# A change to a kernel

A Trainium2 kernel in raw Bass. Each change is traced through the code before it is run; then its result is given, and at the end why.

## The inputs

The reference program's inputs, by name, type and shape:

~~~text
x: float32 [8, 256, 256]
ctx_1024: float32 [8, 256, 256]
L0_attn_Wqkv: float32 [768, 256]
L0_attn_bqkv: float32 [768]
L0_attn_Wo: float32 [256, 256]
L0_attn_bo: float32 [256]
L0_xattn_Wq: float32 [256, 256]
L0_xattn_bq: float32 [256]
L0_xattn_Wk: float32 [256, 256]
L0_xattn_bk: float32 [256]
L0_xattn_Wv: float32 [256, 256]
L0_xattn_bv: float32 [256]
L0_xattn_gamma: float32 [256]
L0_xattn_beta: float32 [256]
L0_ffn_w_router: float32 [256, 8]
L0_ffn_wi: float32 [8, 256, 1024]
L0_ffn_wo: float32 [8, 1024, 256]
~~~

## The kernel

This version passes the check below. Parts that the changes do not touch are left out, as marked.

~~~python
from contextlib import ExitStack
import concourse.bass as bass
from concourse import mybir
F32 = mybir.dt.float32
BF16 = mybir.dt.bfloat16
U32 = mybir.dt.uint32
ALU = mybir.AluOpType
ACT = mybir.ActivationFunctionType
AX = mybir.AxisListType.X
P = 128
B, T, D = 8, 256, 256
H, HD, WIN = 16, 16, 64
C = D // P
STEP_B = 2
ST = STEP_B * T
STEPS = B // STEP_B
TT = ST // P
QT = T // P
NT = B * QT
G = H // 4
# ... lines 21 to 25 left out
E, TOPK, CAP, F = 8, 2, 160, 1024
GROUPS = 2
GT = NT // GROUPS
SLOTS = GROUPS * CAP
FC = F // P
FULL = SLOTS // P
REST = SLOTS - FULL * P
# ... lines 33 to 64 stand in the diff
    return WORK_JOBS[seg[0] + seg[1] if seg[0] == "Y1" else seg[0]]
XB = 6
# ... lines 67 to 74 left out
class WorkTurns:
    def __init__(self):
        self.local = {}
        self.total = {}
# ... lines 79 to 85 stand in the diff
                    self.local[(name, seg, j)] = (b, count[b])
                    count[b] += 1
# ... lines 88 to 90 left out
        name, it = phase
# ... lines 92 to 97 left out
def wait(eng, sem, value):
    if not isinstance(value, int) or value > 0:
        eng.wait_ge(sem, value)
def attention_and_experts(nc: bass.Bass, a, out):
    turns = WorkTurns()
    with ExitStack() as ctx:
        def sb(name, shape, dt=F32):
            return ctx.enter_context(nc.sbuf_tensor(name, shape, dt))
        def sem(name):
            return ctx.enter_context(nc.semaphore(name))
# ... lines 108 to 110 left out
        pv = ctx.enter_context(nc.psum_tensor("pv", [P, 512], F32))
# ... lines 112 to 118 left out
        wqkvT = sb("wqkvT", [P, C, 3 * D])
        woT = sb("woT", [P, C, D])
        wc = {n: sb(f"w{n}_c", [P, C, D]) for n in "qkv"}
        bias_rows = sb("bias_rows", [4 * C, P])
        bias = sb("bias", [P, 2, 2 * C])
# ... lines 124 to 128 left out
        xres = sb("xres", [P, NT, D])
        xin = sb("xin", [P, TT, D])
        ctxin = sb("ctxin", [P, TT, D])
        xb = sb("xb", [P, TT, D])
        xT = sb("xT", [P, C, ST])
        fq = {"s": sb("fq_s", [P, C, ST]), "c": sb("fq_c", [P, C, ST])}
# ... lines 135 to 141 stand in the diff
        for i, key in enumerate(("sq", "sk", "cq", "ck")):
            stack[key] = arena[:, i * ARENA_U:(i + 1) * ARENA_U].bitcast(BF16).rearrange("p (h t) -> p h t", h=H)
# ... lines 144 to 152 left out
        ynT = sb("ynT", [P, C, T])
# ... lines 154 to 157 left out
        lnv = sb("lnv", [P, QT])
        newton = sb("newton", [P, QT])
# ... lines 160 to 166 stand in the diff
        onesb = sb("onesb", [P, P], BF16)
# ... lines 168 to 182 stand in the diff
        put = sb("put", [P, GROUPS * TOPK * GT], U32)
# ... lines 184 to 191 left out
        assert at <= 4 * ARENA_U
# ... lines 193 to 199 stand in the diff
        y_dram = nc.dram_tensor("expert_y", [E * SLOTS + 1, D], F32).ap()
        cleared = sem("cleared"); zeros_ready = sem("zeros_ready"); routed = sem("routed")
        diff_ready = sem("diff_ready"); expd_ready = sem("expd_ready"); choice_ready = sem("choice_ready")
        counted = sem("counted"); put_done = sem("put_done"); got_sem = [sem(f"got{i}") for i in range(NT // QT)]
# ... lines 204 to 208 left out
        out_ready = sem("out_ready"); out_stored = [sem(f"out_stored{i}") for i in range(2)]
        w_in = sem("w_in"); w_in2 = sem("w_in2"); x_in = sem("x_in"); ctx_in = sem("ctx_in")
# ... lines 211 to 213 left out
        nat_full = [sem(f"nat_full{i}") for i in range(2)]
        nat_free = [sem(f"nat_free{i}") for i in range(2)]
        byk_full = [sem(f"byk_full{i}") for i in range(2)]
        pv_full = sem("pv_full")
# ... lines 218 to 224 stand in the diff
        m_stored = sem("m_stored"); m_rows = sem("m_rows")
        exp_ready = sem("exp_ready")
        x1_ready = sem("x1_ready"); x2_ready = sem("x2_ready")
        x2_free = sem("x2_free")
        var_ready = sem("var_ready"); rstd_ready = sem("rstd_ready"); lnv_ready = sem("lnv_ready")
        dve_seq = sem("dve_seq"); pool_seq = sem("pool_seq")
# ... lines 231 to 253 stand in the diff
                eng.wait_ge(work_free[b], n + 1)
# ... lines 255 to 265 left out
        def _(sp):
# ... lines 267 to 276 left out
            for dst, src in ((bv["s"], a["L0_attn_bqkv"][2 * D:3 * D]), (bv["c"], a["L0_xattn_bv"]), (bo, a["L0_attn_bo"]),
                             (gamma, a["L0_xattn_gamma"]), (beta, a["L0_xattn_beta"])):
                sp.dma_start(dst[:, :], src.partition_broadcast(P)).then_inc(w_in, 16)
            for i in range(1, STEPS):
                sp.dma_start(xres[:, i * TT:(i + 1) * TT, :], x_v[:, i * TT:(i + 1) * TT, :]).then_inc(x_in, 16)
            for n in "qkv":
# ... lines 283 to 325 stand in the diff
                wait(sp, m_rows, were_loaded)
# ... lines 327 to 334 stand in the diff
                sp.dma_start(wi[i], wi_v[:, bass.ds(e, 1), :, :].rearrange("p e c f -> p (e c) f")).then_inc(wi_in[i], 16)
                sp.dma_start(wo[i], wo_v[:, bass.ds(e, 1), :, :].rearrange("p e c f -> p (e c) f")).then_inc(wo_in[i], 16)
# ... lines 337 to 366 left out
        def _(pe):
            def work_job(phase, seg, j, emit):
                b, n = turns.at(phase, seg, j)
                wait(pe, work_free[b], n)
                emit(work[b]).then_inc(work_full[b], 1)
            def transposes(bank, srcs):
                for i, src in enumerate(srcs):
                    last = nc.tensor.transpose(bank[:, i * P:(i + 1) * P], src, ident[:, :])
                return last
            def by_feature(bank, w, m):
                for c in range(C):
                    last = nc.tensor.matmul(bank[:, :], w[:, c, m * P:(m + 1) * P], xT[:, c, :], start=(c == 0), stop=(c == C - 1))
                return last
            def by_token(bank, w, t0):
                for t in range(2):
                    for c in range(C):
                        last = nc.tensor.matmul(bank[:, t * D:(t + 1) * D], xT[:, c, (t0 + t) * P:(t0 + t + 1) * P], w[:, c, :],
                                                start=(c == 0), stop=(c == C - 1))
                return last
            def chunks_in(phase, seg, src):
                for c in range(C):
                    work_job(phase, seg, c, lambda bank: transposes(bank, [src[:, t, c * P:(c + 1) * P] for t in range(TT)]))
            pe.wait_ge(consts, 1)
            pe.wait_ge(w_in, 16 * W_LOADS)
            for m in range(8):
# ... lines 392 to 412 stand in the diff
                    pe.wait_ge(w_in2, 16 * 4)
                chunks_in(ph, seg, ctxin)
                emptied(pe, ph, seg, 0, 1)
                for m in range(C):
                    work_job(ph, seg, C + m, lambda bank: by_feature(bank, wc["k"], m))
# ... lines 418 to 429 stand in the diff
                w = mask.shape[2]
                for i, (lhsT, rhs) in enumerate(pairs):
                    last = nc.tensor.matmul(bank[:, i * w:(i + 1) * w], lhsT, rhs, start=False, stop=(i == len(pairs) - 1))
# ... lines 433 to 440 stand in the diff
                k1 = t0 + T - mq1[layer].shape[2]
                banks = [(mq0[layer], range(4 * g, 4 * g + 4), t0, t0)]
                banks += [(mq1[layer], range(4 * g + 2 * n, 4 * g + 2 * n + 2), t0 + P, k1) for n in range(2)]
                for i, (mask, heads, q0, k0) in enumerate(banks):
                    job = 3 * g + i
# ... lines 446 to 448 left out
            def M(ph, seg, step, layer, b):
                pe.wait_ge(mp_ready, unit(step, layer, b) + 1)
                def rows(bank):
                    o = bank[:, :].bitcast(BF16)
                    for t in range(QT):
                        last = nc.tensor.transpose(o[:, t * P:(t + 1) * P], mp[:, t, :], identb[:, :])
# ... lines 455 to 466 stand in the diff
                        cols, src = ((0, KEYS0[layer]), (0, KEYS0[layer])) if kt == 0 else ((P, T), (256, 384))
                        last = nc.tensor.matmul(pv[32 * j:32 * j + 32, cols[0]:cols[1]], vone[layer][:, b * QT + kt, h, :],
                                                probs[:, g % 2, j, src[0]:src[1]], start=(kt == 0), stop=(kt == QT - 1),
                                                skip_group_check=True)
                last.then_inc(pv_full, 1)
            def T_(ph, seg, step, layer, b, g):
                q, k = stack[layer + "q"], stack[layer + "k"]
# ... lines 474 to 487 stand in the diff
                    product_v(ph, step, U, layer, b, g - 1)
                if g == G - 1:
# ... lines 490 to 496 stand in the diff
                    work_job(ph, seg, QT, lambda bank: transposes(
                        bank, [fq["c"][:, c, b * T + t * P:b * T + (t + 1) * P] for t in range(QT) for c in range(C)]))
            def Y2(ph, seg, step, layer, b):
# ... lines 500 to 504 left out
                def project(bank):
                    for t in range(QT):
                        for c in range(C):
                            last = nc.tensor.matmul(bank[:, t * D:(t + 1) * D], ynT[:, c, t * P:(t + 1) * P], woT[:, c, :],
                                                    start=(c == 0), stop=(c == C - 1))
                    return last
                work_job(ph, seg, 0, project)
            def R(ph, seg, step, layer, b):
# ... lines 513 to 516 left out
                def router(bank):
                    for t in range(QT):
                        for c in range(C):
                            last = nc.tensor.matmul(bank[:, t * 8:(t + 1) * 8], x2T[:, c, t * P:(t + 1) * P], wr[:, c, :],
                                                    start=(c == 0), stop=(c == C - 1))
# ... lines 522 to 536 stand in the diff
                wait(pe, ex_free[b], n)
                emit(banks8[b]).then_inc(ex_full[b], 1)
# ... lines 539 to 541 left out
                    def emit(bank):
                        for t in range(FULL + 1):
                            n = P if t < FULL else REST
                            mm = nc.tensor.transpose(bank[:, t * P:t * P + n], xe[i][0:n, t, c * P:(c + 1) * P], ident[0:n, 0:n])
                        return mm
# ... lines 547 to 550 left out
                    def emit(bank):
                        for c in range(C):
                            mm = nc.tensor.matmul(bank[:, 0:SLOTS], wi[i][:, c, f * P:(f + 1) * P], xeT[i][:, c, :],
                                                  start=(c == 0), stop=(c == C - 1))
                        return mm
# ... lines 556 to 561 left out
                    def emit(bank):
                        for f in range(FC):
                            mm = nc.tensor.matmul(bank[:, 0:D], hT[i][:, f, t * P:(t + 1) * P], wo[i][:, f, :],
                                                  start=(f == 0), stop=(f == FC - 1))
                        return mm
# ... lines 567 to 586 left out
        def _(act):
            nc.scalar.preload_act_table_set("natural_log_exp_and_others")
            def take(phase, seg, j, emit):
                b, n = turns.at(phase, seg, j)
                act.wait_ge(work_full[b], n + 1)
                return emit(work[b]).then_inc(work_free[b], 1)
            def copy_out(phase, seg, j, dst, cols=512):
                take(phase, seg, j, lambda bank: nc.scalar.activation(dst, bank[:, 0:cols] if dst.ndim == 2 else
                     bank[:, 0:cols].rearrange("p (a b) -> p a b", a=dst.shape[1]), ACT.Copy))
            def xT_out(ph, seg):
                for c in range(C):
                    copy_out(ph, seg, c, xT[:, c, :])
            def f_out(phase, seg, j, dst, part, func, bias, scale):
                def emit(bank):
                    nc.scalar.activation(dst, bank[:, :], func, bias=bias, scale=scale)
                    return nc.scalar.activation(part, bank[:, :], func, bias=bias, scale=scale)
                take(phase, seg, j, emit)
# ... lines 604 to 643 stand in the diff
                    if i < 2:
# ... lines 645 to 652 left out
            def rstd_of(number):
                act.wait_ge(var_ready, number + 1)
# ... lines 655 to 671 stand in the diff
                b, n = expert_turn(job, it)
                act.wait_ge(ex_full[b], n + 1)
                emit(banks8[b]).then_inc(ex_free[b], 1)
# ... lines 675 to 692 left out
        def _(dve):
# ... lines 694 to 702 left out
            def split23(dst, f, rest, last_sem, before):
                wait(dve, last_sem, before)
                link(V.tensor_tensor(rest, f, dst[0], ALU.subtract))
                link(V.tensor_copy(dst[1], rest))
                V.tensor_tensor(dst[2], rest, dst[1], ALU.subtract).then_inc(last_sem, 1)
            bk, n = turns.at(("pro", 0), ("W",), 8)
            dve.wait_ge(work_full[bk], n + 1)
            by_col = work[bk][:, 0:4 * C].rearrange("p (l m) -> p l m", l=2)
# ... lines 711 to 723 stand in the diff
                    v = vone[layer][:, 2 * n:2 * n + 2, :, 0:HD]
# ... lines 725 to 728 left out
                    else:
# ... lines 730 to 742 stand in the diff
                    job = 3 * g + i
                    bank = nat[job % 2]
                    dve.wait_ge(nat_full[job % 2], U * 6 + job // 2 + 1)
# ... lines 746 to 751 left out
                    V.tensor_reduce(dst, src, AX, ALU.max, negate=True).then_inc(nat_free[job % 2], 1)
                if g == G - 1:
                    for n in range(2):
                        dve.wait_ge(nat_free[n], (U + 1) * 6)
# ... lines 756 to 768 stand in the diff
                link(V.tensor_scalar(newton[:, :], newton[:, :], -0.5, 1.5, ALU.mult, ALU.add))
# ... lines 770 to 773 left out
            def Y1(ph, seg, step, layer, b):
# ... lines 775 to 785 left out
                dve.wait_ge(work_full[bk], n + 1)
# ... lines 787 to 798 stand in the diff
                dve.wait_ge(xb_ready, step + 1)
# ... lines 800 to 812 stand in the diff
            link(i)
            V.tensor_tensor(diff[:, :, :], top[:, :, :], top[:, :, 0:1].broadcast_to([P, NT, 8]), ALU.subtract).then_inc(diff_ready, 1)
# ... lines 815 to 861 left out
            for n in range(NT // QT):
                dve.wait_ge(got_sem[n], QT * TOPK * 16)
                wait(dve, out_ready, n)
                for k in range(TOPK):
                    for t in range(QT):
                        tile = n * QT + t
                        i = V.scalar_tensor_tensor(out=r[:, t, :], in0=got[:, tile * TOPK + k, :], scalar=gates[:, tile, k:k + 1],
# ... lines 869 to 875 stand in the diff
            seq = [0]
            def link(ins):
# ... lines 878 to 919 left out
            g_.memset(goes_on[:, :].rearrange("p (a b) -> p a b", b=TOPK * GT)[:, :, 0:1], 0.0).then_inc(zeros_ready, 1)
            pool.wait_ge(zeros_ready, 1)
# ... lines 922 to 960 stand in the diff
            for tile in range(NT):
# ... lines 962 to 991 left out
~~~

## The check

Each version is built for the chip and then run in the instruction-level simulator with its race detector on. The run must end, and the outputs must be finite and agree with the reference within bounds. A version can fail by a data race, a semaphore race, a deadlock, NaN or inf, wrong values, a read of memory that it has not written, or a refusal by the build. The simulator fills memory that was never written with NaN and refuses most reads of bytes that still belong to an earlier tile. The race detector takes semaphore waits and drains, with what follows from them, as order. Queue order serves between TensorE's matmuls and transposes, except in the row-tile case below; on another engine it does not order a compute instruction's write after an earlier compute instruction's read, whatever the distance. It also counts as data races, when nothing orders them, two engines on one PSUM bank and 32-partition quadrant, reads included; two matmuls from different row tiles of one tiling mode into one bank and quadrant; and two Pool instructions in which different Q7 cores both read or both write the same 16 partitions, the cores being counted from each operand's start partition. A wait on an engine's compute instruction covers its earlier compute instructions. Most reads of SBUF or PSUM bytes last written under another tensor's name are refused, padding included.

## Change 1, to the kernel above

~~~diff
--- before.py
+++ after.py
@@ -33,32 +33,23 @@
 BAD = 4096.0
 NEG = -3.0e38
 EPS = 1e-5
-PROLOGUE = (
-    [("SF",)] + [("N", "s", 0, g) for g in range(G)] + [("CK",), ("M", "s", 0)]
-    + [("N", "s", 1, 0), ("N", "s", 1, 1), ("T", "s", 0, 0), ("N", "s", 1, 2), ("T", "s", 0, 1), ("N", "s", 1, 3)]
-    + [("T", "s", 0, 2), ("M", "s", 1), ("T", "s", 0, 3), ("Y1", "s", 0), ("T", "s", 1, 0), ("Y2", "s", 0)]
-    + [("T", "s", 1, 1), ("Y3", "s", 0), ("T", "s", 1, 2), ("T", "s", 1, 3), ("Y1", "s", 1), ("CV",), ("Y2", "s", 1)]
-    + [("Y3", "s", 1), ("CQ",)]
+BODY = (
+    [("N", "s", 1, 0), ("N", "s", 1, 1), ("T", "s", 0, 0), ("N", "s", 1, 2), ("T", "s", 0, 1), ("N", "s", 1, 3)]
+    + [("T", "s", 0, 2), ("M", "s", 1), ("T", "s", 0, 3), ("T", "s", 1, 0), ("Y1", "s", 0), ("T", "s", 1, 1)]
+    + [("Y2", "s", 0), ("T", "s", 1, 2), ("Y3", "s", 0), ("L3", "s", 0), ("T", "s", 1, 3), ("CQ", "c", 0), ("Y1", "s", 1)]
+    + [("SX",), ("Y2", "s", 1), ("SQ",), ("Y3", "s", 1), ("SK",), ("L3", "s", 1), ("SV",), ("CQ", "c", 1), ("XB",)]
+    + [("N", "c", 0, g) for g in range(G)] + [("N", "c", 1, 0), ("M", "c", 0), ("N", "c", 1, 1), ("N", "c", 1, 2)]
+    + [("T", "c", 0, 0), ("N", "c", 1, 3), ("T", "c", 0, 1), ("N", "s", 0, 0), ("M", "c", 1), ("T", "c", 0, 2)]
+    + [("N", "s", 0, 1), ("T", "c", 0, 3), ("T", "c", 1, 0), ("Y1", "c", 0), ("N", "s", 0, 2), ("T", "c", 1, 1)]
+    + [("L1", "c", 0), ("N", "s", 0, 3), ("T", "c", 1, 2), ("L2", "c", 0), ("M", "s", 0), ("T", "c", 1, 3)]
+    + [("CK",), ("Y1", "c", 1), ("R", "c", 0), ("L1", "c", 1), ("CV",), ("L2", "c", 1), ("R", "c", 1)]
 )
-LOOP = (
-    [("SF",)] + [("N", "c", 0, g) for g in range(G)] + [("N", "c", 1, 0), ("M", "c", 0)]
-    + [("N", "c", 1, g) for g in range(1, G)] + [("T", "c", 0, 0), ("M", "c", 1), ("T", "c", 0, 1)]
-    + [("T", "c", 0, 2), ("T", "c", 0, 3), ("Y1", "c", 0)]
-    + [("N", "s", 0, 0), ("N", "s", 0, 1), ("T", "c", 1, 0), ("N", "s", 0, 2), ("T", "c", 1, 1), ("N", "s", 0, 3)]
-    + [("R", "c", 0), ("T", "c", 1, 2), ("M", "s", 0), ("T", "c", 1, 3), ("Y1", "c", 1)]
-    + [("N", "s", 1, 0), ("N", "s", 1, 1), ("T", "s", 0, 0), ("N", "s", 1, 2), ("T", "s", 0, 1), ("N", "s", 1, 3)]
-    + [("R", "c", 1), ("T", "s", 0, 2), ("M", "s", 1), ("T", "s", 0, 3), ("Y1", "s", 0), ("T", "s", 1, 0), ("Y2", "s", 0)]
-    + [("T", "s", 1, 1), ("Y3", "s", 0), ("T", "s", 1, 2), ("T", "s", 1, 3), ("Y1", "s", 1), ("CK",), ("Y2", "s", 1)]
-    + [("CV",), ("Y3", "s", 1), ("CQ",)]
-)
-EPILOGUE = (
-    [("N", "c", 0, g) for g in range(G)] + [("N", "c", 1, 0), ("M", "c", 0)]
-    + [("N", "c", 1, g) for g in range(1, G)] + [("T", "c", 0, 0), ("M", "c", 1), ("T", "c", 0, 1)]
-    + [("T", "c", 0, 2), ("T", "c", 0, 3), ("Y1", "c", 0)]
-    + [("T", "c", 1, 0), ("T", "c", 1, 1), ("R", "c", 0), ("T", "c", 1, 2), ("T", "c", 1, 3), ("Y1", "c", 1)]
-    + [("R", "c", 1)]
-)
-WORK_JOBS = {"SF": 8, "CK": 4, "CV": 2, "CQ": 4, "M": 1, "Y1s": 2, "Y1c": 3, "Y2": 1, "Y3": 1, "R": 2, "W": 9}
+def for_next(seg):
+    return seg[0] in ("SX", "SQ", "SK", "SV", "XB", "CK", "CV") or seg[0:3] in (("N", "s", 0), ("M", "s", 0))
+PROLOGUE = [("SX",), ("SQ",), ("SK",), ("SV",), ("XB",), ("CK",), ("CV",)] + [("N", "s", 0, g) for g in range(G)] + [("M", "s", 0)]
+LOOP = BODY
+EPILOGUE = [seg for seg in BODY if not for_next(seg)]
+WORK_JOBS = {"SX": 2, "SQ": 2, "SK": 2, "SV": 2, "CK": 4, "CV": 2, "CQ": 2, "M": 1, "Y1s": 2, "Y1c": 3, "Y2": 1, "Y3": 1, "R": 2, "W": 9}
 WB = 2
 W_LOADS = 10
 def jobs_of(seg):
@@ -79,7 +70,7 @@
         for name, plan in (("pro", [("W",)] + PROLOGUE), ("loop", LOOP), ("epi", EPILOGUE)):
             n, count = 0, [0] * WB
             for seg in plan:
-                if seg[0] in ("N", "T"):
+                if seg[0] in ("N", "T", "XB", "L1", "L2", "L3"):
                     continue
                 for j in range(jobs_of(seg)):
                     b = n % WB
@@ -135,7 +126,8 @@
         fk = sb("fk", [P, C, ST])
         resq = sb("resq", [P, ST])
         resk = sb("resk", [P, ST])
-        parts = {"q": sb("parts_q", [P, C, 3, ST], BF16), "k": sb("parts_k", [P, C, 3, ST], BF16)}
+        parts = {k: sb(f"parts_{k}", [P, C, 3, ST], BF16) for k in ("sq", "cq", "k")}
+        parts["sk"] = parts["ck"] = parts["k"]
         arena = sb("arena", [P, 4 * H * ST // 2])
         ARENA_U = H * ST // 2
         stack = {}
@@ -160,7 +152,7 @@
         eps = sb("eps", [P, 1])
         x1 = sb("x1", [P, TT, D])
         x2 = sb("x2", [P, QT, D])
-        x2T = sb("x2T", [P, C, T])
+        x2T = ynT
         logits = sb("logits", [P, NT, E])
         iota_e = sb("iota_e", [P, E])
         tri = sb("tri", [P, P], BF16)
@@ -168,15 +160,13 @@
         NM = GROUPS * E * TOPK * GT
         goes_on = sb("goes_on", [P, NM])
         gbase = sb("gbase", [P, GROUPS, TOPK * GT])
-        top = sb("top", [P, NT, 8])
-        topi = sb("topi", [P, NT, 8], U32)
-        diff = sb("diff", [P, NT, 8])
-        expd = sb("expd", [P, NT, 8])
+        top, topi, diff, expd = (fk[:, 0, i * NT * 8:(i + 1) * NT * 8].rearrange("p (t e) -> p t e", e=8) for i in range(4))
+        topi = topi.bitcast(U32)
         esum = sb("esum", [P, NT])
         gates = sb("gates", [P, NT, TOPK])
         idxf = sb("idxf", [P, NT, TOPK])
         choice = sb("choice", [P, NM], BF16)
-        before = sb("before", [P, NM])
+        before = fk[:, 1, 0:NM]
         pos = sb("pos", [P, GROUPS, TOPK * GT])
         slot = sb("slot", [P, GROUPS, TOPK * GT])
         late = sb("late", [P, GROUPS, TOPK * GT])
@@ -193,7 +183,7 @@
         YE = FULL * D + P
         ye = [xb[:, :, :].rearrange("p a b -> p (a b)")[:, 0:YE], ctxin[:, :, :].rearrange("p a b -> p (a b)")[:, 0:YE]]
         got = arena[:, 0:NT * TOPK * D].rearrange("p (n d) -> p n d", d=D)
-        zeros = sb("zeros", [P, D])
+        zeros = sb("zeros", [P, D // 2])
         part_dram = {k: nc.dram_tensor(f"part_{k}", [D, 3, ST], BF16).ap() for k in ("sq", "sk", "cq", "ck")}
         m_dram = nc.dram_tensor("m_rows", [MR, H, T], BF16).ap()
         x_dram = nc.dram_tensor("expert_x", [E * SLOTS, D], F32).ap()
@@ -218,7 +208,8 @@
         yT_ready = sem("yT_ready")
         xin_ready = sem("xin_ready"); xb_ready = sem("xb_ready")
         split = {"q": sem("split_q"), "k": sem("split_k")}
-        stored = {"q": sem("stored_q"), "k": sem("stored_k")}
+        stored = {k: sem(f"stored_{k}") for k in ("sq", "cq", "k")}
+        stored["sk"] = stored["ck"] = stored["k"]
         stacked = {k: sem(f"stacked_{k}") for k in ("sq", "sk", "cq", "ck")}
         v_ready = sem("v_ready")
         mp_ready = sem("mp_ready")
@@ -231,23 +222,29 @@
         done = sem("done")
         def unit(step, layer, b):
             return step * 4 + (b if layer == "s" else 2 + b)
+        EXP0, PV0, YT0 = 2, 2, 1
+        def q_splits(step, layer, b=0):
+            if layer == "s":
+                return 0 if isinstance(step, int) else (step * 3 - 1) * C
+            return (step * 3 + 1 + (b if isinstance(step, int) else 2 * b)) * C
+        def k_splits(step, layer):
+            return (step * 2 + (0 if layer == "s" else 1)) * C
         def norms_before(step, layer, b):
             return step * 6 + (b if layer == "s" else 2 + 2 * b)
         def walk(handlers, fori):
-            def run(plan, phase, s_step, c_step):
+            def run(plan, phase, step, following):
                 for seg in plan:
                     f = handlers.get(seg[0])
                     if f is not None:
-                        step = c_step if len(seg) > 1 and seg[1] == "c" else s_step
-                        f(phase, seg, step, *seg[1:])
-            run(PROLOGUE, ("pro", 0), 0, 0)
+                        f(phase, seg, following if for_next(seg) else step, *seg[1:])
+            run(PROLOGUE, ("pro", 0), None, 0)
             with fori(0, STEPS - 1) as it:
                 if "begin" in handlers:
                     handlers["begin"]()
-                run(LOOP, ("loop", it), it + 1, it)
+                run(LOOP, ("loop", it), it, it + 1)
             if "begin" in handlers:
                 handlers["begin"]()
-            run(EPILOGUE, ("epi", 0), STEPS, STEPS - 1)
+            run(EPILOGUE, ("epi", 0), STEPS - 1, None)
         def emptied(eng, phase, seg, *jobs):
             for j in jobs:
                 b, n = turns.at(phase, seg, j)
@@ -283,43 +280,48 @@
                 sp.dma_start(wc[n][:, :, :], a[f"L0_xattn_W{n}"].rearrange("(c p) n -> p c n", p=P)).then_inc(w_in2, 16)
             sp.dma_start(wr[:, :, :], a["L0_ffn_w_router"].rearrange("(c p) e -> p c e", p=P)).then_inc(w_in2, 16)
             sp.wait_ge(zeros_ready, 1)
-            sp.dma_start(x_dram.rearrange("(n p) d -> p n d", p=P),
-                         zeros[:, :].unsqueeze(1).broadcast_to([P, E * SLOTS // P, D])).then_inc(cleared, 16)
-            sp.dma_start(y_dram[E * SLOTS:E * SLOTS + 1, :], zeros[0:1, :]).then_inc(cleared, 16)
+            sp.dma_start(x_dram.rearrange("(p n) (a d) -> p (n a) d", p=P, a=2),
+                         zeros[:, :].unsqueeze(1).broadcast_to([P, E * SLOTS // P * 2, D // 2])).then_inc(cleared, 16)
+            sp.dma_start(y_dram[E * SLOTS:E * SLOTS + 1, :].rearrange("o (a d) -> o a d", a=2),
+                         zeros[0:1, :].unsqueeze(1).broadcast_to([1, 2, D // 2])).then_inc(cleared, 16)
             ctx_v = a["ctx_1024"].rearrange("b (t p) d -> p (b t) d", p=P)
             part_v = {k: v.rearrange("(h r) s t -> r s h t", r=HD) for k, v in part_dram.items()}
             def held(*values):
                 for v in values:
-                    if not isinstance(v, int):
+                    if v is not None and not isinstance(v, int):
                         sp.compute_val(v)
                 return values
-            def stack_side(layer, side, step, waits):
+            def stack_side(layer, side, step, n_split, n_loads, tokens, free):
                 key = layer + side
-                n_before = step * 2 + (0 if layer == "s" else 1)
-                was_loaded, is_split, is_stored = held(step * (6 * 16), (n_before + 1) * C, (n_before + 1) * 16)
-                waits = [(s, held(v)[0]) for s, v in waits]
-                sp.wait_ge(split[side], is_split)
-                wait(sp, stacked[key], was_loaded)
-                sp.dma_start(part_dram[key].rearrange("(c p) s t -> p c s t", p=P), parts[side][:, :, :, :])\
-                    .then_inc(stored[side], 16)
-                for s, v in waits:
-                    wait(sp, s, v)
-                sp.wait_ge(stored[side], is_stored)
+                *is_split, is_stored, is_free = held(*(n_split + c + 1 for c in range(C)), (n_loads + 1) * (C * 16), free)
+                t0, t1 = tokens
+                if is_free is not None:
+                    sp.wait_ge(pv_full, is_free)
+                for c in range(C):
+                    sp.wait_ge(split[side], is_split[c])
+                    sp.dma_start(part_dram[key][c * P:(c + 1) * P, :, t0:t1], parts[key][:, c, :, t0:t1]).then_inc(stored[key], 16)
+                sp.wait_ge(stored[key], is_stored)
                 slots = Q_SLOTS if side == "q" else K_SLOTS
                 for i, part in enumerate(slots):
-                    sp.dma_start(stack[key][i * HD:(i + 1) * HD, :, :], part_v[key][:, part, :, :])\
+                    sp.dma_start(stack[key][i * HD:(i + 1) * HD, :, t0:t1], part_v[key][:, part, :, t0:t1])\
                         .then_inc(stacked[key], 16)
-            def unit_used(layer, step):
-                return [(pv_full, (unit(step, layer, 1) - 4 + 1) * G)]
-            def SF(ph, seg, step):
+            def last_use(layer, step):
+                if isinstance(step, int) and step == 0:
+                    return None
+                return PV0 + (unit(step, layer, 1) - 4 + 1) * G
+            def SX(ph, seg, step):
                 sp.dma_start(ctxin[:, :, :], ctx_v[:, bass.ds(step * TT, TT), :]).then_inc(ctx_in, 16)
-                stack_side("s", "q", step, unit_used("s", step))
+            def SQ(ph, seg, step):
+                stack_side("s", "q", step, q_splits(step, "s"), step, (0, ST), last_use("s", step))
+            def SK(ph, seg, step):
                 if isinstance(step, int):
                     emptied(sp, ph, ("W",), 6, 7)
-                stack_side("s", "k", step, [])
-            def CQ(ph, seg, step):
-                stack_side("c", "k", step, unit_used("c", step))
-                stack_side("c", "q", step, [])
+                stack_side("s", "k", step, k_splits(step, "s"), step * 2, (0, ST), last_use("s", step))
+            def CK(ph, seg, step):
+                stack_side("c", "k", step, k_splits(step, "c"), step * 2 + 1, (0, ST), last_use("c", step))
+            def CQ(ph, seg, step, layer, b):
+                stack_side("c", "q", step, q_splits(step, "c", b), step * STEP_B + b, (b * T, (b + 1) * T),
+                           PV0 + (unit(step, "s", 0) + 1) * G)
             def M(ph, seg, step, layer, b):
                 were_loaded, are_stored = held(unit(step, layer, b) * 16, unit(step, layer, b) * 16 + 16)
                 emptied(sp, ph, seg, 0)
@@ -327,8 +329,8 @@
                 sp.dma_start(m_dram.rearrange("m h t -> (m h) t"), mT[:, :]).then_inc(m_stored, 16)
                 sp.wait_ge(m_stored, are_stored)
                 sp.dma_start(stack[layer + "q"][KR:KR + MR, :, b * T:(b + 1) * T], m_dram).then_inc(m_rows, 16)
-            walk({"SF": SF, "CQ": CQ, "M": M}, sp.Fori)
-            sp.wait_ge(pv_full, 2 * B * G)
+            walk({"SX": SX, "SQ": SQ, "SK": SK, "CK": CK, "CQ": CQ, "M": M}, sp.Fori)
+            sp.wait_ge(pv_full, PV0 + 2 * B * G)
             wi_v = a["L0_ffn_wi"].rearrange("e (c p) f -> p e c f", p=P)
             wo_v = a["L0_ffn_wo"].rearrange("e (c p) d -> p e c d", p=P)
             def load_weights(e, i):
@@ -392,21 +394,24 @@
                 work_job(("pro", 0), ("W",), m,
                          lambda bank: transposes(bank, [arena[:, m * D + c * P:m * D + (c + 1) * P] for c in range(C)]))
             work_job(("pro", 0), ("W",), 8, lambda bank: nc.tensor.transpose(bank[:, 0:4 * C], bias_rows[:, :], ident[0:4 * C, 0:4 * C]))
-            def SF(ph, seg, step):
+            def SX(ph, seg, step):
                 if isinstance(step, int):
                     pe.wait_ge(x_in, 16)
                 else:
                     pe.wait_ge(xin_ready, step)
                 chunks_in(ph, seg, xin)
+            def SQ(ph, seg, step):
                 if isinstance(step, int):
                     emptied(pe, ph, ("W",), 6, 7)
-                emptied(pe, ph, seg, 0, 1)
+                emptied(pe, ph, ("SX",), 0, 1)
                 for m in range(C):
-                    work_job(ph, seg, C + m, lambda bank: by_feature(bank, wqkvT, m))
+                    work_job(ph, seg, m, lambda bank: by_feature(bank, wqkvT, m))
+            def SK(ph, seg, step):
                 for m in range(C):
-                    work_job(ph, seg, 2 * C + m, lambda bank: by_feature(bank, wqkvT, C + m))
+                    work_job(ph, seg, m, lambda bank: by_feature(bank, wqkvT, C + m))
+            def SV(ph, seg, step):
                 for n in range(2):
-                    work_job(ph, seg, 3 * C + n, lambda bank: by_token(bank, wqkvT[:, :, 2 * D:3 * D], 2 * n))
+                    work_job(ph, seg, n, lambda bank: by_token(bank, wqkvT[:, :, 2 * D:3 * D], 2 * n))
             def CK(ph, seg, step):
                 pe.wait_ge(ctx_in, (step + 1) * 16)
                 if isinstance(step, int):
@@ -418,12 +423,18 @@
             def CV(ph, seg, step):
                 for n in range(2):
                     work_job(ph, seg, n, lambda bank: by_token(bank, wc["v"], 2 * n))
-            def CQ(ph, seg, step):
-                pe.wait_ge(x1_ready, (step + 1) * STEP_B)
-                chunks_in(ph, seg, x1)
-                emptied(pe, ph, seg, 0, 1)
-                for m in range(C):
-                    work_job(ph, seg, C + m, lambda bank: by_feature(bank, wc["q"], m))
+            def CQ(ph, seg, step, layer, b):
+                pe.wait_ge(x1_ready, step * STEP_B + b + 1)
+                work_job(ph, seg, 0, lambda bank: transposes(
+                    bank, [x1[:, b * QT + t, c * P:(c + 1) * P] for c in range(C) for t in range(QT)]))
+                emptied(pe, ph, seg, 0)
+                def project(bank):
+                    for m in range(C):
+                        for c in range(C):
+                            last = nc.tensor.matmul(bank[:, m * T:(m + 1) * T], wc["q"][:, c, m * P:(m + 1) * P], xT[:, c, b * T:(b + 1) * T],
+                                                    start=(c == 0), stop=(c == C - 1))
+                    return last
+                work_job(ph, seg, 1, project)
             def bank_scores(bank, full, mask, pairs):
                 n = mask.shape[1] * mask.shape[2]
                 nc.tensor.matmul(bank[:, 0:n], identb[:, :], mask[:, :, :].rearrange("p a b -> p (a b)"), start=True, stop=False)
@@ -433,8 +444,11 @@
                 last.then_inc(full, 1)
             def N(ph, seg, step, layer, b, g):
                 q, k = stack[layer + "q"], stack[layer + "k"]
+                if g == 0 and layer == "c":
+                    pe.wait_ge(stacked["cq"], (step * STEP_B + b + 1) * (6 * 16))
                 if b == 0 and g == 0:
-                    pe.wait_ge(stacked[layer + "q"], (step + 1) * (6 * 16))
+                    if layer == "s":
+                        pe.wait_ge(stacked["sq"], (step + 1) * (6 * 16))
                     pe.wait_ge(stacked[layer + "k"], (step + 1) * (6 * 16))
                 U = unit(step, layer, b)
                 t0 = b * T
@@ -455,12 +469,10 @@
                     return last
                 work_job(ph, seg, 0, rows)
             def product_v(ph, step, U, layer, b, g):
-                pe.wait_ge(exp_ready, U * (3 * G) + 3 * g + 3)
-                if g == 0 and layer == "s":
-                    emptied(pe, ph, ("SF",), 3 * C, 3 * C + 1)
-                elif g == 0:
+                pe.wait_ge(exp_ready, EXP0 + U * (3 * G) + 3 * g + 3)
+                if g == 0 and layer == "c":
                     pe.wait_ge(v_ready, (step + 1) * 2)
-                wait(pe, yT_ready, U * G + g)
+                pe.wait_ge(yT_ready, YT0 - 1 + U * G + g + 1)
                 for kt in range(QT):
                     for j in range(4):
                         h = 4 * g + j
@@ -474,14 +486,13 @@
                 U = unit(step, layer, b)
                 if g == 0:
                     pe.wait_ge(m_rows, U * 16 + 16)
-                    if ph[0] == "pro" and b == 0:
-                        pe.wait_ge(ones_ready, 1)
+                    pe.wait_ge(ones_ready, 1)
                 t0, n0 = b * T, KEYS0[layer]
                 banks = [(mk0[layer], range(4 * g + 2 * n, 4 * g + 2 * n + 2), t0, t0, n0) for n in range(2)]
                 banks.append((mk1[layer], range(4 * g, 4 * g + 4), t0 + P, t0 + P, P))
                 for i, (mask, heads, k0, q0, w) in enumerate(banks):
                     job = 3 * g + i
-                    wait(pe, exp_ready, U * (3 * G) + job - 1)
+                    pe.wait_ge(exp_ready, EXP0 + U * (3 * G) + job - 1)
                     bank_scores(byk[job % 2], byk_full[job % 2], mask,
                                 [(k[0:KR + MR, h, k0:k0 + P], q[0:KR + MR, h, q0:q0 + w]) for h in heads])
                 if g > 0:
@@ -490,7 +501,7 @@
                     product_v(ph, step, U, layer, b, g)
             def Y1(ph, seg, step, layer, b):
                 U = unit(step, layer, b)
-                pe.wait_ge(yT_ready, (U + 1) * G)
+                pe.wait_ge(yT_ready, YT0 + (U + 1) * G)
                 for t in range(QT):
                     work_job(ph, seg, t, lambda bank: transposes(bank, [yT[:, g, t * P:(t + 1) * P] for g in range(G)]))
                 if layer == "c":
@@ -522,15 +533,17 @@
                     return last
                 work_job(ph, seg, 1, router)
             pe.wait_ge(consts, 2)
-            walk({"SF": SF, "CK": CK, "CV": CV, "CQ": CQ, "N": N, "M": M, "T": T_, "Y1": Y1, "Y2": Y2, "Y3": Y3, "R": R}, pe.Fori)
+            pe.sem_inc(pv_full, PV0)
+            walk({"SX": SX, "SQ": SQ, "SK": SK, "SV": SV, "CK": CK, "CV": CV, "CQ": CQ, "N": N, "M": M, "T": T_, "Y1": Y1, "Y2": Y2,
+                  "Y3": Y3, "R": R}, pe.Fori)
             pe.wait_ge(choice_ready, 1)
             pe.wait_ge(consts, 2)
             nc.tensor.matmul(spare[:, 0:NM], tri[:, :], choice[:, :], start=True, stop=True)
             nc.tensor.matmul(spare[:, NM:2 * NM], onesb[:, :], choice[:, :], start=False, stop=True, skip_group_check=True)\
                 .then_inc(counted, 1)
             emptied(pe, ("epi", 0), ("R", "c", 1), 0, 1)
-            pe.wait_ge(exp_ready, 2 * B * 3 * G)
-            pe.wait_ge(yT_ready, 2 * B * G)
+            pe.wait_ge(exp_ready, EXP0 + 2 * B * 3 * G)
+            pe.wait_ge(yT_ready, YT0 + 2 * B * G)
             pe.wait_ge(routed, 1)
             def ex_job(job, it, emit):
                 b, n = expert_turn(job, it)
@@ -604,40 +617,44 @@
             for m in range(8):
                 dst = wqkvT[:, :, m * P:(m + 1) * P] if m < 6 else woT[:, :, (m - 6) * P:(m - 5) * P]
                 copy_out(("pro", 0), ("W",), m, dst, cols=2 * P)
-            def q_step(step, layer):
-                return step * 2 + (0 if layer == "s" else 1)
-            def SF(ph, seg, step):
+            def SX(ph, seg, step):
                 xT_out(ph, seg)
+            def SQ(ph, seg, step):
                 if isinstance(step, int):
                     emptied(act, ph, ("W",), 8)
                     act.wait_ge(consts, 2)
-                wait(act, stored["q"], q_step(step, "s") * 16)
                 for m in range(C):
-                    f_out(ph, seg, C + m, fq["s"][:, m, :], parts["q"][:, m, 0, :], ACT.Identity, bias[:, 0, m:m + 1], 0.25)
-                wait(act, stored["k"], q_step(step, "s") * 16)
+                    f_out(ph, seg, m, fq["s"][:, m, :], parts["sq"][:, m, 0, :], ACT.Identity, bias[:, 0, m:m + 1], 0.25)
+            def SK(ph, seg, step):
+                wait(act, stored["k"], step * 2 * (C * 16))
                 for m in range(C):
-                    f_out(ph, seg, 2 * C + m, fk[:, m, :], parts["k"][:, m, 0, :], ACT.Identity, bias[:, 0, C + m:C + m + 1], 1.0)
+                    f_out(ph, seg, m, fk[:, m, :], parts["sk"][:, m, 0, :], ACT.Identity, bias[:, 0, C + m:C + m + 1], 1.0)
             def CK(ph, seg, step):
                 xT_out(ph, seg)
-                act.wait_ge(stored["k"], q_step(step, "c") * 16)
+                act.wait_ge(stored["k"], (step * 2 + 1) * (C * 16))
                 for m in range(C):
-                    f_out(ph, seg, C + m, fk[:, m, :], parts["k"][:, m, 0, :], ACT.Relu, bias[:, 1, C + m:C + m + 1], 1.0)
-            def CQ(ph, seg, step):
-                xT_out(ph, seg)
-                act.wait_ge(stored["q"], q_step(step, "c") * 16)
-                for m in range(C):
-                    f_out(ph, seg, C + m, fq["c"][:, m, :], parts["q"][:, m, 0, :], ACT.Relu, bias[:, 1, m:m + 1], 0.25)
+                    f_out(ph, seg, C + m, fk[:, m, :], parts["ck"][:, m, 0, :], ACT.Relu, bias[:, 1, C + m:C + m + 1], 1.0)
+            def CQ(ph, seg, step, layer, b):
+                copy_out(ph, seg, 0, xT[:, :, b * T:(b + 1) * T])
+                def emit(bank):
+                    t = slice(b * T, (b + 1) * T)
+                    for m in range(C):
+                        act_in = bank[:, m * T:(m + 1) * T]
+                        nc.scalar.activation(fq["c"][:, m, t], act_in, ACT.Relu, bias=bias[:, 1, m:m + 1], scale=0.25)
+                        last = nc.scalar.activation(parts["cq"][:, m, 0, t], act_in, ACT.Relu, bias=bias[:, 1, m:m + 1], scale=0.25)
+                    return last
+                take(ph, seg, 1, emit)
             def M(ph, seg, step, layer, b):
                 U = unit(step, layer, b)
                 wait(act, m_stored, U * 16)
                 take(ph, seg, 0, lambda bank: nc.scalar.activation(mT[:, :], bank[0:MR * H, :].bitcast(BF16)[:, 0:T], ACT.Copy))
             def yT_out(U, g):
-                act.wait_ge(pv_full, U * G + g + 1)
+                act.wait_ge(pv_full, PV0 + U * G + g + 1)
                 nc.scalar.activation(yT[:, g, :], pv[:, 0:T], ACT.Copy).then_inc(yT_ready, 1)
             def T_(ph, seg, step, layer, b, g):
                 U = unit(step, layer, b)
                 n0 = KEYS0[layer]
-                wait(act, pv_full, U * G + g - 1)
+                act.wait_ge(pv_full, PV0 + U * G + g - 1)
                 for i in range(3):
                     job = 3 * g + i
                     act.wait_ge(byk_full[job % 2], U * 6 + job // 2 + 1)
@@ -655,17 +672,19 @@
                 nc.scalar.activation(lnv[:, :], mv[:, :, 1], ACT.Ln, bias=eps[:, :]).then_inc(lnv_ready, 1)
                 act.wait_ge(lnv_ready, number + 1)
                 nc.scalar.activation(rstd[:, :], lnv[:, :], ACT.Exp, scale=-0.5).then_inc(rstd_ready, 1)
-            def Y1(ph, seg, step, layer, b):
-                if layer == "c":
-                    for i in range(2):
-                        rstd_of(norms_before(step, layer, b) + i)
-            def Y3(ph, seg, step, layer, b):
+            def L3(ph, seg, step, layer, b):
                 rstd_of(norms_before(step, layer, b))
+            def L1(ph, seg, step, layer, b):
+                rstd_of(norms_before(step, layer, b))
+            def L2(ph, seg, step, layer, b):
+                rstd_of(norms_before(step, layer, b) + 1)
             def Y2(ph, seg, step, layer, b):
                 copy_out(ph, seg, 0, ynT[:, :, :])
             def R(ph, seg, step, layer, b):
                 copy_out(ph, seg, 0, x2T[:, :, :])
-            walk({"SF": SF, "CK": CK, "CQ": CQ, "M": M, "T": T_, "Y1": Y1, "Y2": Y2, "Y3": Y3, "R": R}, act.Fori)
+            act.sem_inc(exp_ready, EXP0)
+            act.sem_inc(yT_ready, YT0)
+            walk({"SX": SX, "SQ": SQ, "SK": SK, "CK": CK, "CQ": CQ, "M": M, "T": T_, "L1": L1, "L2": L2, "L3": L3, "Y2": Y2, "R": R}, act.Fori)
             act.wait_ge(diff_ready, 1)
             nc.scalar.activation(expd[:, :, :], diff[:, :, :], ACT.Exp).then_inc(expd_ready, 1)
             def ex_take(job, it, emit):
@@ -711,13 +730,9 @@
             V.tensor_scalar(bias[:, :, 0:C], by_col[:, :, 0:C], 0.25, None, ALU.mult)
             V.tensor_copy(bias[:, :, C:2 * C], by_col[:, :, C:2 * C]).then_inc(work_free[bk], 1)
             dve.wait_ge(w_in, 16 * W_LOADS)
-            def q_split(ph, seg, layer, n_before):
-                for m in range(C):
-                    emptied(dve, ph, seg, C + m)
-                    split23([parts["q"][:, m, i, :] for i in range(3)], fq[layer][:, m, :], resq[:, :], split["q"],
-                            n_before * C + m)
             def v_out(ph, seg, j0, layer, step):
-                wait(dve, pv_full, (unit(step, layer, 1) - 4 + 1) * G)
+                if not isinstance(step, int):
+                    dve.wait_ge(pv_full, PV0 + (unit(step, layer, 1) - 4 + 1) * G)
                 for n in range(2):
                     b, cnt = turns.at(ph, seg, j0 + n)
                     dve.wait_ge(work_full[b], cnt + 1)
@@ -730,13 +745,21 @@
                         V.tensor_tensor(v, src, bvb, ALU.add).then_inc(work_free[b], 1)
                         emptied(dve, ph, seg, j0 + n)
                         V.tensor_scalar(v, v, 0.0, None, ALU.max).then_inc(v_ready, 1)
-            def SF(ph, seg, step):
-                q_split(ph, seg, "s", step * 2)
-                v_out(ph, seg, 3 * C, "s", step)
+            def SQ(ph, seg, step):
+                for m in range(C):
+                    emptied(dve, ph, seg, m)
+                    split23([parts["sq"][:, m, i, :] for i in range(3)], fq["s"][:, m, :], resq[:, :], split["q"],
+                            q_splits(step, "s") + m)
+            def SV(ph, seg, step):
+                v_out(ph, seg, 0, "s", step)
             def CV(ph, seg, step):
                 v_out(ph, seg, 0, "c", step)
-            def CQ(ph, seg, step):
-                q_split(ph, seg, "c", step * 2 + 1)
+            def CQ(ph, seg, step, layer, b):
+                emptied(dve, ph, seg, 1)
+                t = slice(b * T, (b + 1) * T)
+                for m in range(C):
+                    split23([parts["cq"][:, m, i, t] for i in range(3)], fq["c"][:, m, t], resq[:, 0:T], split["q"],
+                            q_splits(step, "c", b) + m)
             def N(ph, seg, step, layer, b, g):
                 U = unit(step, layer, b)
                 for i in range(3):
@@ -756,13 +779,14 @@
                     wait(dve, m_stored, U * 16)
                     link(V.tensor_copy(mp[:, :, 0:H], negm[:, :, :]))
                     split23([mp[:, :, i * H:(i + 1) * H] for i in range(3)], negm[:, :, :], rm[:, :, :], mp_ready, U)
-            def norm(number, dst_of, last):
+            def moments():
                 for t in range(QT):
                     i = V.bn_stats(stats[:, t, :], r[:, t, :])
                 link(i)
                 for t in range(QT):
                     i = V.bn_aggr(mv[:, t, :], stats[:, t, :])
                 i.then_inc(var_ready, 1)
+            def scaled(number, dst_of, last):
                 dve.wait_ge(rstd_ready, number + 1)
                 link(V.tensor_tensor(newton[:, :], rstd[:, :], rstd[:, :], ALU.mult))
                 link(V.scalar_tensor_tensor(out=newton[:, :], in0=mv[:, :, 1], scalar=EPS, in1=newton[:, :], op0=ALU.add, op1=ALU.mult))
@@ -787,12 +811,16 @@
                 V.scalar_tensor_tensor(out=r[:, :, :], in0=work[bk][:, :].rearrange("p (t d) -> p t d", t=QT), scalar=4.0,
                                        in1=ynat[:, :, :], op0=ALU.mult, op1=ALU.add).then_inc(work_free[bk], 1)
                 emptied(dve, ph, seg, QT)
-                norm(norms_before(step, layer, b), lambda t: r[:, t, :], link)
+                moments()
+            def L1(ph, seg, step, layer, b):
+                scaled(norms_before(step, layer, b), lambda t: r[:, t, :], link)
                 link(V.tensor_tensor(r[:, :, :], r[:, :, :], gamma[:, :].unsqueeze(1).broadcast_to([P, QT, D]), ALU.mult))
                 link(V.tensor_tensor(r[:, :, :], r[:, :, :], beta[:, :].unsqueeze(1).broadcast_to([P, QT, D]), ALU.add))
                 link(V.tensor_tensor(r[:, :, :], r[:, :, :], x1[:, b * QT:(b + 1) * QT, :], ALU.add))
+                moments()
+            def L2(ph, seg, step, layer, b):
                 dve.wait_ge(x2_free, step * STEP_B + b + 1)
-                norm(norms_before(step, layer, b) + 1, lambda t: x2[:, t, :], lambda i: i.then_inc(x2_ready, 1))
+                scaled(norms_before(step, layer, b) + 1, lambda t: x2[:, t, :], lambda i: i.then_inc(x2_ready, 1))
             def Y3(ph, seg, step, layer, b):
                 bk, n = turns.at(ph, seg, 0)
                 dve.wait_ge(work_full[bk], n + 1)
@@ -800,13 +828,16 @@
                 V.tensor_tensor(r[:, :, :], work[bk][:, :].rearrange("p (t d) -> p t d", t=QT), xb[:, b * QT:(b + 1) * QT, :],
                                 ALU.add).then_inc(work_free[bk], 1)
                 emptied(dve, ph, seg, 0)
-                norm(norms_before(step, layer, b), lambda t: x1[:, b * QT + t, :], lambda i: i.then_inc(x1_ready, 1))
+                moments()
+            def L3(ph, seg, step, layer, b):
+                scaled(norms_before(step, layer, b), lambda t: x1[:, b * QT + t, :], lambda i: i.then_inc(x1_ready, 1))
             def R(ph, seg, step, layer, b):
                 bk, n = turns.at(ph, seg, 1)
                 dve.wait_ge(work_full[bk], n + 1)
                 V.tensor_copy(logits[:, bass.ds((step * STEP_B + b) * QT, QT), :],
                               work[bk][:, 0:QT * 8].rearrange("p (t e) -> p t e", t=QT)).then_inc(work_free[bk], 1)
-            walk({"begin": begin, "SF": SF, "CV": CV, "CQ": CQ, "N": N, "Y1": Y1, "Y3": Y3, "R": R}, dve.Fori)
+            walk({"begin": begin, "SQ": SQ, "SV": SV, "CV": CV, "CQ": CQ, "N": N, "Y1": Y1, "L1": L1, "L2": L2, "Y3": Y3, "L3": L3,
+                  "R": R}, dve.Fori)
             emptied(dve, ("epi", 0), ("R", "c", 1), 1)
             for t in range(NT):
                 i = V.max(top[:, t, :], logits[:, t, :])
@@ -869,7 +900,8 @@
                                                    in1=xres[:, tile, :] if k == 0 else r[:, t, :], op0=ALU.mult, op1=ALU.add)
                     link(i)
                 wait(dve, out_stored[n % 2], n // 2 * 16)
-                norm(6 * STEPS + n, lambda t: xin[:, (n % 2) * QT + t, :], lambda i: i.then_inc(out_ready, 1))
+                moments()
+                scaled(6 * STEPS + n, lambda t: xin[:, (n % 2) * QT + t, :], lambda i: i.then_inc(out_ready, 1))
         @block.gpsimd
         def _(pool):
             g_ = nc.gpsimd
@@ -922,39 +954,41 @@
             g_.affine_select(out=tri[:, :], in_=tri[:, :], compare_op=ALU.is_ge, fill=0.0, base=0,
                              pattern=[[1, P]], channel_multiplier=-1).then_inc(consts, 1)
             pool.wait_ge(consts, 2)
-            def k_split(ph, seg, j0, n_before):
+            def k_split(ph, seg, key, j0, n_before):
                 for m in range(C):
                     emptied(pool, ph, seg, j0 + m)
-                    p = [parts["k"][:, m, i, :] for i in range(3)]
+                    p = [parts[key][:, m, i, :] for i in range(3)]
                     wait(pool, split["k"], n_before * C + m)
                     link(g_.tensor_tensor(resk[:, :], fk[:, m, :], p[0], ALU.subtract))
                     link(g_.tensor_copy(p[1], resk[:, :]))
                     g_.tensor_tensor(p[2], resk[:, :], p[1], ALU.subtract).then_inc(split["k"], 1)
-            def SF(ph, seg, step):
+            def SX(ph, seg, step):
+                if not isinstance(step, int):
+                    g_.tensor_copy(xin[:, :, :], xres[:, bass.ds(step * TT, TT), :]).then_inc(xin_ready, 1)
+            def XB(ph, seg, step):
                 if isinstance(step, int):
                     pool.wait_ge(x_in, 16 * STEPS)
+                    pool.wait_ge(w_in, 16 * W_LOADS)
                 else:
-                    g_.tensor_copy(xin[:, :, :], xres[:, bass.ds(step * TT, TT), :]).then_inc(xin_ready, 1)
                     pool.wait_ge(xin_ready, step)
                     pool.wait_ge(x1_ready, step * STEP_B)
-                if isinstance(step, int):
-                    pool.wait_ge(w_in, 16 * W_LOADS)
                 g_.tensor_tensor(xb[:, :, :], xin[:, :, :], bo[:, :].unsqueeze(1).broadcast_to([P, TT, D]), ALU.add)\
                     .then_inc(xb_ready, 1)
-                k_split(ph, seg, 2 * C, step * 2)
+            def SK(ph, seg, step):
+                k_split(ph, seg, "sk", 0, k_splits(step, "s"))
                 if isinstance(step, int):
                     emptied(pool, ph, ("W",), 6, 7)
                     pool.wait_ge(split["k"], C)
                     link(g_.memset(stack["sk"][KR:KR + MR, :, :], 1.0))
                     g_.memset(stack["ck"][KR:KR + MR, :, :], 1.0).then_inc(ones_ready, 1)
                     pool.wait_ge(ones_ready, 1)
-            def CQ(ph, seg, step):
-                k_split(ph, ("CK",), C, step * 2 + 1)
+            def CK(ph, seg, step):
+                k_split(ph, seg, "ck", C, k_splits(step, "c"))
             def R(ph, seg, step, layer, b):
                 n = step * STEP_B + b
                 pool.wait_ge(x2_ready, n + 1)
                 g_.tensor_copy(xres[:, bass.ds(n * QT, QT), :], x2[:, :, :]).then_inc(x2_free, 1)
-            walk({"begin": begin, "SF": SF, "CQ": CQ, "R": R}, pool.Fori)
+            walk({"begin": begin, "SX": SX, "XB": XB, "SK": SK, "CK": CK, "R": R}, pool.Fori)
             pool.wait_ge(routed, 1)
             pool.wait_ge(cleared, 32)
             pool.wait_ge(x2_free, B + 1)
~~~

### Trace

1. The hunks in order.
- Plan: three lists become one `BODY`. `SF` splits into SX, SQ, SK, SV and XB, `CQ` becomes one segment per batch, and the norms split off as L1, L2 and L3.
- Turns: the new job-less segments are skipped.
- Buffers: `parts` gets sq, cq and a shared k. `x2T = ynT`. `top`, `topi`, `diff`, `expd` and `before` move into `fk`. `zeros` is halved.
- Semaphores: `stored` gets sq, cq and k. `EXP0, PV0, YT0 = 2, 2, 1` offset `exp_ready`, `pv_full` and `yT_ready`.
- SP: `stack_side` is rewritten with column ranges, and its wait on `stacked[key]` is gone.
- PE, ACT, DVE, Pool: handlers follow the new plan. `product_v` loses its wait for the s-layer V.

2. Offsets. PE issues `pe.sem_inc(pv_full, PV0)`, ACT issues `sem_inc` of 2 and 1. For U=0, job 0 waits exp_ready>=1 and job 1 waits >=2, both met by the initial 2. Job 2 waits 3, the first exp. `product_v` waits yT_ready >= U*4+g+1: 1 at the start, and later exactly the previous copy. ACT's `yT_out` waits 2+U*4+g+1. At the end 2+64 for pv_full matches `PV0 + 2 * B * G`. The numbers agree.

3. Split counts for q on DVE. Prologue SQ uses 0..1. Loop 0 runs CQ b0 at (0+1)*2=2, SQ of step 1 at (3-1)*2=4, and CQ b1 at (0+1+2)*2=6. Loop 2 ends with CQ b1 at 18. Epilogue step 3 gives b0 at 20 and b1 at 22. There is no gap. For k: 0, 2, then 4, 6, in SK, CK order.

4. Unit order. N runs s0, s1, c0, c1, next s0. M and T follow the same order, so `U*6`, `U*16` and `U*12` stay monotone. `mp` is rewritten at N g=3 after `m_stored` >= U*16, and PE's previous M stands earlier in the plan every time (M c1 before N s 0 3). No cycle appears here.

5. Does the s-layer product read V before DVE wrote it? SV precedes N s 0 in the DVE queue. PE waits `mp_ready` in M s 0, incremented by a later DVE instruction, and this covers SV. The overwrite at the next SV waits pv_full >= 2+(4*step+2)*4, the last s product. Closed.

6. xT. CQ b1 writes `xT[:, :, 256:512]` on ACT after `work_full` of a PE job that follows SV's matmuls. MATMULs complete in program order, as the Trainium skill's TensorE page states, so SV's reads are over. SX after CQ b0 is guarded likewise. The transposed bank is c-major, then t, matching `xT[:, :, b * T:(b + 1) * T]`. The same argument covers `x2T = ynT`: R's copy waits for transposes behind Y3's matmuls.

7. `fk` views: 4*16*8=512 columns fill row 0, and NM=2*8*2*8=256 fits row 1. The last Pool split of fk precedes the stack store, then PE's N, then DVE's final work. `zeros` as 128 columns: 2560/128*2=40 pieces per partition of 128 floats fill 20 rows of 256. Closed.

8. parts["sq"] has lost ACT's `stored` wait. PE passed `stacked["sq"]` at N s 0 0 of the earlier step before the new SQ matmul, and SP had waited `stored` before those loads. ACT follows through `work_full`. That orders the rewrite. cq follows the same route through b1's full count.

9. Stack loads, now with two sets per step for cq. `stack_side` issues six loads, each `.then_inc(stacked[key], 16)`, so 96 per call. CQ b0 brings 0 to 96 and CQ b1 96 to 192 at step 0. PE waits in N c 0 0 for `(step * STEP_B + b + 1) * (6 * 16)` = 96, and in N c 1 0 for 192. Question: can b1's loads be in flight while the wait for 96 is open?

10. Plan order is CQ c 0, SX, SQ, SK, CQ c 1, XB, N c 0 0. SP's waits before b1's loads are: pv_full >= 2+(4*step+1)*4 (unit s0 done), the DVE split, and `stored["cq"]` >= 64. In between, SQ and SK wait pv_full of unit s1, `split`, and `stored` of sq and k. None names `stacked["cq"]`. The removed `wait(sp, stacked[key], was_loaded)` was a line that made a new set wait for the old. PE looks at `stacked["cq"]` only in N c, after its own part of CQ c 1, so no route through PE, ACT or DVE carries completion of b0's loads to SP.

11. Possible consequence at step 0: if twelve loads of 16 were outstanding on one semaphore, the wait for 96 could be met, for example, by five loads of b0 and one of b1. The Trainium skill's DMA page says completion is not FIFO per issuing engine, and that two DMAs in flight sharing a semaphore let a later one's increments fill an earlier wait. PE would in that case read columns 0..255 of `stack["cq"]` with one slot block not ordered. The same would then hold at steps 1 to 3 (288 with 384, and so on).

12. Do the other stacked semaphores suffer? sq, sk and ck have one set per step, and the next waits `last_use`, whose pv_full comes after PE's wait on the full count. These are ordered. `stored["cq"]`: SP waits for both stores of a call before the next, so totals only. `m_rows` keeps `wait(sp, m_rows, were_loaded)`.

13. Remaining places. `xin` rewrite on Pool: CK's `link` waits lie between XB's read and the next SX. `xb` waits x1_ready for both batches. `r` is read by L2 c 0 and rewritten in Y1 c 1, whose earlier lines are left out, so that is left open. `ctxin` is reloaded after SP has waited for the CK split, past PE's transposes.

14. Weighing. The arithmetic of offsets and splits holds, and the aliases are ordered. The main doubt is the wait on `stacked["cq"]` for batch 0, if the increments of batch 1's loads can help to meet it. If that is a fault, it is structural, on every step, and the race detector should meet it at the first `N c 0 0`. In time b0's loads probably land long before, so values would likely be right. An unordered read would itself be a data race with the same root. The forecast is a semaphore race.

Verdict before the run: it fails with a semaphore race (chance of passing: 14 in 100).

### Result

The version deadlocked.

~~~text
DeadlockException: Deadlock detected!
simulate(): machine quiescent with 12 timeline(s) still parked — deadlock:
  Core 0: PL waits for an instruction of its own.
  The program has branches, so an instruction said to be still to come may never run.
  Core 0: PL is stuck at I-5294 (TensorTensor, kernel.py:962): split_k (Sem164) is 2 and must be >= 4. PL I-5298 (TensorTensor, kernel.py:964) would add 1, but comes 2 instructions after this wait, on the same engine; 5 more instructions would add to it.
  Core 0: DVE is stuck at I-3992 (TensorReduce, kernel.py:775): nat_full0 (Sem153) is 9 and must be >= 10. PE I-702 (Matmult, kernel.py:443) adds 1 on each pass of its loop, and PE is stuck in that loop at I-734; 41 more instructions would add to it.
  Core 0: ACT is stuck at I-3126 (Activation, kernel.py:665): byk_full0 (Sem157) is 0 an
~~~

## Trying a fix

No step found this; step 3 recounts k as 0, 2, 4, 6 without the waiting line. `k_splits` now returns a count already multiplied by `C`, but `k_split` on Pool still waits for `n_before * C + m`. In the prologue's CK that is 2 * 2 + 0 = 4, while SK made 2: PL's line, short by two. SP then sticks in CK, before M s 0, so PE's first T lacks `m_rows`. That matches ACT's `byk_full0` at 0 and DVE's `nat_full0` at 9: six from unit 0, three from g 0 and 1. The message is cut in ACT's line. The wait must drop the factor; SP already uses the product plainly. Separately, in case the fault of steps 10 and 11 remains, batch 1 now waits for batch 0's `stacked["cq"]`.

~~~diff
--- before.py
+++ after.py
@@ -321,4 +321,6 @@
                 stack_side("c", "k", step, k_splits(step, "c"), step * 2 + 1, (0, ST), last_use("c", step))
             def CQ(ph, seg, step, layer, b):
+                if b == 1:
+                    sp.wait_ge(stacked["cq"], held((step * STEP_B + b) * (6 * 16))[0])
                 stack_side("c", "q", step, q_splits(step, "c", b), step * STEP_B + b, (b * T, (b + 1) * T),
                            PV0 + (unit(step, "s", 0) + 1) * G)
@@ -959,5 +961,5 @@
                     emptied(pool, ph, seg, j0 + m)
                     p = [parts[key][:, m, i, :] for i in range(3)]
-                    wait(pool, split["k"], n_before * C + m)
+                    wait(pool, split["k"], n_before + m)
                     link(g_.tensor_tensor(resk[:, :], fk[:, m, :], p[0], ALU.subtract))
                     link(g_.tensor_copy(p[1], resk[:, :]))
~~~

Pool now waits for 0 to 3 in the prologue and 4 to 7 in the first pass, exactly the splits before each one. SP waits for 96 on `stacked["cq"]` at step 0, then 288 and so on, so batch 1's increments follow those that PE's batch 0 wait counts. These six loads need nothing later, so no cycle arises. The risk is another fault behind the early deadlock, likely in left-out lines around the split norms. Chance of passing: 66 in 100.

The patched version passed the check.

The run confirms that the deadlock is gone; the patched version was not run on a chip. The second hunk, in `k_split`, cures it. The first, in SP's `CQ`, is not proven: no run tested it alone, and none reported the race that the try calls "the fault of steps 10 and 11". In the epilogue, where SP has no SQ or SK between the two `CQ` calls, its wait gives up the overlap of batch 0's loads with batch 1's stores; placed after the `stored` wait in `stack_side`, it would keep that overlap.

## Why change 1 failed

A wait whose missing increments all follow it on its own engine never ends; the message and the code give this rule. Before the change Pool's callers passed the unscaled `step * 2` and `step * 2 + 1`, so the multiplication in `k_split` was right there. A chip would hang on the same count (not run).

The trace in hindsight. Step 3 went wrong. It wrote "For k: 0, 2, then 4, 6" from the helper alone and assumed that every user takes the value as it stands. DVE does so with its own helper, in `q_splits(step, "s") + m`, and SP does, in `n_split + c + 1`. Pool's wait is printed as an unchanged line in the last hunk, and no step quoted it. Step 14's "The arithmetic of offsets and splits holds" repeats the error.

Steps 11 and 14 forecast a semaphore race on `stacked["cq"]`, and no run bears that out. The first run stopped before `N c 0 0`, and the patched version makes SP wait for batch 0's loads in `CQ` before it issues batch 1's. In the failing version no printed SP line names `stacked["cq"]` in a wait before batch 1's loads, but SP does wait there on `stored["cq"]` for batch 1's stores, which stand on the same queue behind batch 0's loads.

To carry over. When a change moves a scale factor into a helper that computes semaphore counts, put the helper's first nonzero value into every wait that uses it, unchanged context lines included, and compare it with the increments that do not themselves come after that wait.
